# A change to a kernel

A Trainium2 kernel in raw Bass. Each change is traced through the code before it is run; then its result is given, and at the end why.

## The inputs

From the reference program:

~~~python
kernel_name = 'mk_seq_preln_d1_jaxref_r4_b359d8'
~~~

The reference program's inputs, by name, type and shape:

~~~text
L0_attn_x: float32 [16, 512, 256]
L0_attn_W_attn: float32 [256, 768]
L0_attn_b_attn: float32 [768]
L0_attn_W_proj: float32 [256, 256]
L0_attn_b_proj: float32 [256]
L0_ffn_ln_scale: float32 [256]
L0_ffn_ln_bias: float32 [256]
L0_ffn_gate_w: float32 [8, 256]
L0_ffn_Wg: float32 [8, 256, 512]
L0_ffn_Wu: float32 [8, 256, 512]
L0_ffn_Wd: float32 [8, 512, 256]
L0_ffn_sWg: float32 [256, 512]
L0_ffn_sWu: float32 [256, 512]
L0_ffn_sWd: float32 [512, 256]
~~~

## The kernel

This version passes the check below. Parts that the changes do not touch are left out, as marked.

~~~python
from contextlib import ExitStack
import numpy as np
import concourse.bass as bass
from concourse import mybir
F32 = mybir.dt.float32
F32R = mybir.dt.float32r
F16 = mybir.dt.float16
BF16 = mybir.dt.bfloat16
I32 = mybir.dt.int32
ALU = mybir.AluOpType
ACT = mybir.ActivationFunctionType
AX_X = mybir.AxisListType.X
# ... lines 13 to 30 left out
def build(nc, x, w_attn, b_attn, w_proj, b_proj, ln_scale, ln_bias, gate_w, Wg, Wu, Wd, sWg, sWu, sWd, rope, out):
# ... lines 32 to 45 left out
    TILES = NTOK // P
# ... lines 47 to 64 left out
    with ExitStack() as ctx:
# ... lines 66 to 133 left out
        y = sb_a("y", [P, 2, C], F32)
        y_t = sb_a("y_t", [P, 2, 2, P], F32)
        xres = sb_a("xres", [P, NT, C], F32)
        x1 = sb_a("x1", [P, 2, 2, C], F32)
        st6b = sb_a("st6b", [P, 2, 6], F32)
        mvb = sb_a("mvb", [P, 2, 2], F32)
        rstdb = sb_a("rstdb", [P, 2], F32)
        xf = sb_a("xf", [P, 2, C], F32)
        xhl = sb_a("xhl", [P, 2, 2, 2, C], F16)
        ctx_a.close()
        wbuf = sb("wbuf", [P, (E + 1) * SLOT], F16)
        wraw = wbuf[:].bitcast(F32).rearrange("p (s n) -> p s n", s=E + 1)
        xrow = sb("xrow", [P, GATHERED, 2 * C], F16)
        xt = sb("xt", [P, 2, 2 * CC, P], F16)
        sg = sb("sg", [P, 2, HID], F32)
        hb = sb("hb", [P, HID], F32)
        hth = sb("hth", [P, HC, P], F16)
        htl = sb("htl", [P, HC, P], F16)
        xt2 = sb("xt2", [P, 2, 2 * CC, 2 * P], F16)
        hb2 = early[:, 0:2 * HID].rearrange("p (h n) -> p h n", h=2)
        hth2, htl2 = (early[:, 2 * HID * k:2 * HID * (k + 1)].bitcast(F16).rearrange(
            "p (a c n) -> p a c n", a=2, c=HC) for k in (1, 2))
        ysb = sb("ysb", [P, ROWS_AHEAD, C], F32)
        x1t = sb("x1t", [P, 2, C], F32)
        spare = wbuf[:, (E - 1) * SLOT:]
        lrow = spare[:, 0:4 * 4 * 2 * C].rearrange("p (a t n) -> p a t n", a=4, t=4)
        xtl = spare[:, 4 * 4 * 2 * C:4 * 4 * 2 * C + 2 * 2 * 2 * CC * P].rearrange(
            "p (a t c n) -> p a t c n", a=2, t=2, c=2 * CC)
        zero_h = sb("zero_h", [P, 2 * C], F16)
        ones_b = sb("ones_b", [P, P], BF16)
        before_b = sb("before_b", [P, P], BF16)
        rvar = sb("rvar", [P, 2, TILES], F32)
        rhalf = sb("rhalf", [P, TILES], F32)
        lg = sb("lg", [P, TILES, E], F32)
        lg2 = sb("lg2", [P, TILES, E], F32)
        tmp = sb("tmp", [P, TILES, E], F32)
        oh = sb("oh", [P, 2, TILES, E], F32)
        sel = sb("sel", [P, TILES, E], BF16)
        m12 = sb("m12", [P, 4, TILES], F32)
        rw = sb("rw", [P, 6, TILES], F32)
        iota_e = sb("iota_e", [P, E], F32)
        iota_j = sb("iota_j", [P, TILES], F32)
        iota_u = sb("iota_u", [1, UNITS], F32)
        iota_s = sb("iota_s", [1, SINGLE], F32)
        incl = sb("incl", [P, E, TILES], F32)
        zeros = sb("zeros", [P, TILES], F32)
        nblk = sb("nblk", [P, 10, E], F32)
        one_from = sb("one_from", [P, 1], F32)
        slot_f = sb("slot_f", [P, 2, TILES], F32)
        slot_i = sb("slot_i", [P, 2, TILES], I32)
        row_i = sb("row_i", [P, 3, 2, TILES], I32)
        dest_i = sb("dest_i", [P, TILES, 2], I32)
        tok_w = sb("tok_w", [P, TILES, 2, 2], I32)
        tok_rows = sb("tok_rows", [P, BLOCKS, 2], I32)
        no_tok = sb("no_tok", [P, BLOCKS, 2], I32)
        row_w = sb("row_w", [P, BLOCKS], F32)
        unit_cmp = sb("unit_cmp", [1, UNITS, E - 1], F32)
        unit_f = sb("unit_f", [1, UNITS], F32)
        unit_off = sb("unit_off", [1, UNITS], I32)
        one_cmp = sb("one_cmp", [1, SINGLE, E - 1], F32)
        one_f = sb("one_f", [1, 3, SINGLE], F32)
        spilt = sb("spilt", [1, 1], F32)
        dbl_new = sb("dbl_new", [1, DBL, E - 1], F32)
        dbl_first = sb("dbl_first", [1, DBL], F32)
        blk_f = sb("blk_f", [1, DBL, 2], F32)
        blk_turn = sb("blk_turn", [1, 2 * DBL], F32)
        blk_wait = sb("blk_wait", [1, 2 * DBL], I32)
        ps_g, ps_u, ps_h, ps_x, ps_z, ps_l = bank[0], bank[1], bank[2], bank[3], bank[4], bank[5]
        ps_x16 = ps_x[:].bitcast(F16)
        ps_lx = [bank[k][:].bitcast(F16) for k in (6, 7)]
        ps_r = bank[6:8]
        ps_gate, ps_up, ps_down = (bank[0], bank[2]), (bank[1], bank[5]), (bank[4], bank[6])
        names = ("k_filled const_in w_in x_in0 x_in1 res_in ops0 ops1 qks0 qks1 "
                 "pool_const attn_w qk_topped biascols scales_done "
                 "xn_done shift_done xnT_in xh_done xl_done qk_in qkh_done qkl_done v_in v_done "
                 "s_in max_done m_in m_done mrow_in t_in exp_done sel_done pv_in o_done "
                 "ot_in y_done yT_in yT_done pr_in x1_done xb_done "
                 "var_done rstd_done varb_done rstdb_done xf_done hi_done lo_done "
                 "x1_out0 x1_out1 xhl_out0 xhl_out1 dve_link pool_link "
                 "shw_in shsplit_done misc_in bconst row_in0 row_in1 rowg0 rowg1 rowg2 rowg3 rowg4 rowg5 rowg6 rowg7 x1t_in0 x1t_in1 w_exp "
                 "xT_in xt_done g_in sg_done u_in h_done hT_in hh_done hl_done yp_in y_out "
                 "y_st0 y_st1 lg_in top_in topped wmax_done whi_done wlo_done gprep gsum "
                 "stats_taken x1_taken route_var route_rstd exp_in exp_out sel_ready ranks_in slots_done "
                 "zero_st scattered rows_in blk_done added0 added1 added2 added3 spare_st "
                 "lrow_in0 lrow_in1 lrow_in2 lrow_in3 lxT_in lxt_done0 lxt_done1 row_w_done "
                 "weights_done pool_passed sp_passed dve_passed").split()
        S = {n: sem(n) for n in names}
        ops_in = [S["ops0"], S["ops1"]]
        qk_stored = [S["qks0"], S["qks1"]]
        x_loaded = [S["x_in0"], S["x_in1"]]
        x1_stored = [S["x1_out0"], S["x1_out1"]]
        xhl_stored = [S["xhl_out0"], S["xhl_out1"]]
        XN_BANK, QK_BANK, V_BANK = (ps_q, ps_y), (ps_s[0], ps_s[1], ps_o, ps_q), ps_t
        EXP_AT, RANKS_AT = 15, 16
        LAG, MAXIMA, M_ROWS, M_SP, O_OUT = 8, 0, 1, 2, 3
        MIX = (0, 2, 2, 3)
        XN_T, XN_HIGH, XN_LOW = ((0, 1), (0, 2)), ((0, 1), (0, 2)), ((0, 1), (0, 3))
        QK, QK_HIGH = ((0, 4), (1, 4), (2, 4), (3, 1)), ((1, 0), (2, 0), (3, 0), (3, 4))
        QK_LOW = ((1, 0), (2, 0), (3, 0), (0, 1))
        V_PROJ, V_PROJ_B, VALUES = ((1, 2), (2, 1)), ((1, 3), (2, 1)), ((1, 3), (2, 3))
        QK_STORE, QK_LOAD = ((2, 3), (0, 2)), ((2, 3), (0, 3))
        STATS, VARIANCE, RSTD, SHIFT = ((1, 0), (1, 2)), (1, 4), (1, 4), (2, 1)
        NORMALISE = ((2, 2), (2, 3), (2, 3), (3, 3))
        O_T = ((1, 4), (2, 2), (3, 2), (0, 1))
        DIVIDE = ((2, 1), (2, 2), (3, 2), (0, 2))
        Y_T, Y_OUT = ((2, 3), (0, 3)), ((3, 1), (0, 4))
        PROJ, PROJ_B = ((3, 3), (1, 1)), ((3, 4), (1, 1))
        X_BIAS = ((1, 4), (3, 2), (3, 2), (3, 2))
        X1, X1_STATS, X1_VARIANCE = ((3, 4), (1, 1)), ((0, 0), (1, 2)), ((0, 4), (2, 4))
        RSTD_B, ROWS = ((0, 4), (3, 0)), ((1, 3), (3, 1))
        HIGH, LOW = ((1, 4), (3, 1)), ((2, 0), (3, 3))
        XRES, ROWS_OUT = (1, 2), ((2, 1), (3, 4))
        PREP_MAX, PREP_TOP, PREP_SCALE, PREP_SUM = (0, 4), (1, 0), (1, 1), (1, 1)
        PREP_HIGH, PREP_LOW = ((1, 2), (1, 3), (1, 4)), ((1, 3), (1, 4), (2, 0))
        def head_lag(table, j):
            return 0 if table[j] >= O_T[0] else 1
        def half_lag(j, *tables):
            lag, before = head_lag(PROJ_B, j), PROJ_B[j]
            for table in tables:
                lag += table[j] < before
                before = table[j]
            assert lag < 2
            return lag
        STEPS = (X1, X1_STATS, X1_VARIANCE, RSTD_B, ROWS, HIGH, LOW, ROWS_OUT)
        def heads_here(at, table, b, prev, prev2):
            return [(j, b - 1 - head_lag(table, j)) for j in range(len(table))
                    if table[j] == at and (prev2 if head_lag(table, j) else prev)]
        def halves_here(at, table, b, prev, prev2):
            before = STEPS[:[table is t for t in STEPS].index(True) + 1]
            return [(j, b - 1 - half_lag(j, *before)) for j in range(2)
                    if table[j] == at and (prev2 if half_lag(j, *before) else prev)]
        def batches(engine, body):
            full = dict(cur=True, prev=True, prev2=True, nxt=True, nxt2=True)
            body(0, 0, **{**full, "prev": False, "prev2": False})
            body(1, 1, **{**full, "prev2": False})
            body(2, 0, **full)
            for b in range(3, NB - 3):
                body(b, b % 2, **full)
            body(NB - 3, 1, **full)
            body(NB - 2, 0, **{**full, "nxt2": False})
            body(NB - 1, 1, **{**full, "nxt2": False, "nxt": False})
            body(NB, 0, cur=False, prev=True, prev2=True, nxt=False, nxt2=False)
            body(NB + 1, 1, cur=False, prev=False, prev2=True, nxt=False, nxt2=False)
        row_loaded = [S["row_in0"], S["row_in1"]]
        row_gathered = [S[f"rowg{k}"] for k in range(GATHERED)]
        y_added = [S[f"added{k}"] for k in range(ROWS_AHEAD)]
        y_stored = [S["y_st0"], S["y_st1"]]
        x1_loaded = [S["x1t_in0"], S["x1t_in1"]]
        lrow_loaded = [S[f"lrow_in{k}"] for k in range(4)]
        LQ = TILES // 4
        LOGITS_END = LQ // 2
        ROUTE_END = 22
        MAX_END = ROUTE_END + 3 * E
        SPLIT_AT = TILES - 2 * E
        LOADS_AT = ROUTE_END - 3 * (E // 2)
        N_SH = TILES
        N_ALL = TILES + BLOCKS
        def shared_blocks(engine, body, beside=None, first=None, second=None, middle=None, link=None, links=0):
            for n in range(4):
                body(n, n % 2, n // 2, n > 0, True)
            with engine.Fori(2, LOGITS_END // 2) as i:
                for k in range(2):
                    body(2 * i + k, k, i, True, True)
            for n in range(LOGITS_END, ROUTE_END):
                body(n, n % 2, n // 2, True, False)
                if beside:
                    beside(n)
            before = link.n if link else 0
            with engine.Fori(0, E // 2) as i:
                if link:
                    link.base = i * links
                for k in range(6):
                    body(6 * i + (ROUTE_END + k), k % 2, 3 * i + (ROUTE_END + k) // 2, True, False)
                    if first:
                        first(2 * i + k // 3, k % 3)
            if link:
                assert link.n - before == links, link.n - before
                link.base, link.n = 0, before + E // 2 * links
            for n in range(MAX_END, SPLIT_AT):
                body(n, n % 2, n // 2, True, False)
            if middle:
                middle()
            pieces = ((0, 1), (2,), (3, 4), (5,))
            with engine.Fori(0, E // 2 - 1) as i:
                for k in range(4):
                    body(4 * i + (SPLIT_AT + k), k % 2, 2 * i + (SPLIT_AT + k) // 2, True, False)
                    if second:
                        for m in pieces[k]:
                            second(2 * i + m // 3, m % 3)
            for k in range(4):
                n = TILES - 4 + k
                body(n, n % 2, n // 2, True, False)
                if second:
                    for m in pieces[k]:
                        second(E - 2 + m // 3, m % 3)
        def unit_size(u):
            return 0 if u < 0 or u >= UNITS else 2 if u < DBL else 1
        def routed_units(engine, body):
            for u in range(4):
                body(u, 2 * u, 2 * u, 0, [unit_size(u + k) for k in (-1, 0, 1)])
            with engine.Fori(1, DBL // 4 - 1) as i:
                for k in range(4):
                    body(4 * i + k, 8 * i + 2 * k, 2 * k, i, [2, 2, 2])
            for u in range(DBL - 4, UNITS):
                first = 2 * u if u < DBL else 2 * DBL + u - DBL
                body(u, first, first % GATHERED, first // GATHERED, [unit_size(u + k) for k in (-1, 0, 1)])
        def slot_parity(u, slot):
            return u % 2 if isinstance(u, int) else slot // 2 % 2
        def slot_of(slot, turn, step):
            at = slot + step
            return at % GATHERED, turn + at // GATHERED
        def power_scale(dve, link, r):
            link.link(dve, nc.vector.tensor_scalar(top[:, r], top[:, r], 1e-9, None, ALU.max))
            link.link(dve, nc.vector.tensor_scalar(top[:, r].bitcast(I32), top[:, r].bitcast(I32), 0x7F800000,
                                                   None, ALU.bitwise_and))
            link.link(dve, nc.vector.reciprocal(inv[:, r], top[:, r]))
            link.link(dve, nc.vector.tensor_scalar(wsc[:, r], inv[:, r], 2.0 ** 14, None, ALU.mult))
        def scale_columns(dve, link, r):
            power_scale(dve, link, r)
            nc.vector.tensor_scalar(silu_s[:, r:r + 1], top[:, r, 0:1], 2.0 ** -25, None, ALU.mult)
            nc.vector.tensor_scalar(h_s[:, r:r + 1], inv[:, r, 0:1], 2.0 ** -28, None, ALU.mult)
            link.link(dve, nc.vector.scalar_tensor_tensor(out=y_s[:, r:r + 1], in0=top[:, r, 0:1],
                                                          scalar=2.0 ** -11, in1=top[:, r, 1:2],
                                                          op0=ALU.mult, op1=ALU.mult))
            link.link(dve, nc.vector.tensor_tensor(y_s[:, r:r + 1], y_s[:, r:r + 1], top[:, r, 2:3], ALU.mult))
            nc.vector.tensor_copy(wsc[:, r, 3:4], wsc[:, r, 0:1]).then_inc(S["wlo_done" if r == 0 else "top_in"], 1)
        MATS = ((WG, CC * HID), (WU, CC * HID), (WD, HC * C))
        block = ctx.enter_context(nc.Block())
        @block.sync
        def _(sp):
            def load_x(b, par):
                sp.dma_start(x_in[:, par], xv[b]).then_inc(x_loaded[par], 16)
            def store_qk(n, par, j):
                sp.wait_ge(S["qkl_done"], 4 * n + 2 * j + 2)
                sp.sem_inc(S["sp_passed"], 1)
                if some(LOADS * (n - 1)):
                    sp.wait_ge(ops_in[j], LOADS * (n - 1))
                    sp.sem_inc(S["sp_passed"], 1)
# ... lines 372 to 374 left out
            def load_qk(n, par, j, third, a):
                if third == a == 0:
                    sp.wait_ge(qk_stored[j], 32 * n + 32)
                    sp.sem_inc(S["sp_passed"], 1)
                    if some(UN * (4 * (n - 2) + 2 * j + 2)):
                        sp.wait_ge(S["t_in"], UN * (4 * (n - 2) + 2 * j + 2))
                        sp.sem_inc(S["sp_passed"], 1)
# ... lines 382 to 385 left out
            def load_shift(G, par, g):
                sp.wait_ge(S["m_done"], G + 1)
                sp.sem_inc(S["sp_passed"], 1)
# ... lines 389 to 414 left out
            def store_half(b, j):
                sp.wait_ge(S["lo_done"], 2 * b + j + 1)
                sp.sem_inc(S["sp_passed"], 1)
# ... lines 418 to 420 left out
            def body(b, par, cur, prev, prev2, nxt, nxt2):
                if nxt2:
                    sp.wait_ge(S["xn_done"], b + 1)
                    sp.sem_inc(S["sp_passed"], 1)
                    load_x(b + 2, par)
                for g in range(NG):
                    G = 4 * b + g
                    has1 = (cur or g < 1) and (prev or g >= 1)
                    for s in range(UN):
# ... lines 430 to 439 left out
                                load_qk(n, npar, j, piece // 2, piece % 2)
                        if prev and (g, s) == XRES:
                            if some(2 * (b - 1)):
                                sp.wait_ge(S["x1_done"], 2 * (b - 1))
                                sp.sem_inc(S["sp_passed"], 1)
                            sp.dma_start(xres[:], xv[b - 1]).then_inc(S["res_in"], 16)
                        for j, bp in halves_here((g, s), ROWS_OUT, b, prev, prev2):
                            store_half(bp, j)
            batches(sp, body)
            sp.wait_ge(S["lo_done"], 2 * NB)
            for stored in (*x1_stored, *xhl_stored):
                sp.wait_ge(stored, 16 * NB)
            def rows(n, par):
                if some(n - 1):
                    sp.wait_ge(S["xT_in"], n - 1)
                    sp.sem_inc(S["sp_passed"], 1)
                sp.dma_start(xrow[:, par], xhl_d[bass.ds(n * P, P), :]).then_inc(row_loaded[par], 16)
            def residual_rows(n, par):
                if some(n - 1):
                    sp.wait_ge(S["y_out"], n - 1)
                    sp.sem_inc(S["sp_passed"], 1)
                sp.dma_start(x1t[:, par], x1_d[bass.ds(n * P, P), :]).then_inc(x1_loaded[par], 16)
            def logit_rows(q, buf):
                if some(2 * q - 6):
                    sp.wait_ge(S["lxT_in"], 2 * q - 6)
                    sp.sem_inc(S["sp_passed"], 1)
                sp.dma_start(lrow[:, buf], xhl_d[bass.ds(q * 4 * P, 4 * P), :].rearrange("(t p) n -> p t n", p=P)
                             ).then_inc(lrow_loaded[buf], 16)
            rows(0, 0)
            logit_rows(0, 0)
            rows(1, 1)
            logit_rows(1, 1)
            residual_rows(0, 0)
            logit_rows(2, 2)
            logit_rows(3, 3)
            sp.wait_ge(S["bconst"], 1)
            sp.dma_start(tok_d.rearrange("(p n) o -> p (n o)", p=P), no_tok[:].rearrange("p n o -> p (n o)")
                         ).then_inc(S["zero_st"], 16)
            sp.dma_start(xhl_d[NTOK:, :], zero_h[:]).then_inc(S["spare_st"], 16)
            sp.dma_start(out[NTOK:, :], zero_h[:].bitcast(F32)).then_inc(S["spare_st"], 16)
            def body(n, par, half, prev, with_logits):
                if not isinstance(n, int) or n < TILES - 2:
                    rows(n + 2, par)
                if not isinstance(n, int) or n < TILES - 1:
                    residual_rows(n + 1, 1 - par)
                if prev:
                    sp.wait_ge(S["y_out"], n)
                    sp.sem_inc(S["sp_passed"], 1)
                    sp.dma_start(out[bass.ds((n - 1) * P, P), :], ysb[:, 1 - par]).then_inc(y_stored[1 - par], 16)
                if with_logits:
                    logit_rows(2 * n + 4, 2 * par)
                    logit_rows(2 * n + 5, 2 * par + 1)
            def load_matrix(e, k):
                if some(48 * e + 16 * k):
                    sp.wait_ge(S["w_exp"], 48 * e + 16 * k)
                    sp.sem_inc(S["sp_passed"], 1)
                (off, n), src = MATS[k], (Wg, Wu, Wd)[k]
                dst = wraw[:, bass.ds(e + 1, 1), off // 2:off // 2 + n]
                w = src[bass.ds(e, 1)].rearrange("o (c p) n -> p (o c) n", p=P)
                sp.dma_start(dst.rearrange("p o (c n) -> p (o c) n", n=w.shape[2]), w).then_inc(S["w_exp"], 16)
            for n in range(2):
                body(n, n, 0, n > 0, True)
            with sp.Fori(1, LOGITS_END // 2 - 1) as i:
                for k in range(2):
                    body(2 * i + k, k, i, True, True)
            for n in range(LOGITS_END - 2, ROUTE_END):
                body(n, n % 2, n // 2, True, False)
                if 0 <= n - LOADS_AT < 3 * (E // 2):
                    load_matrix((n - LOADS_AT) // 3, (n - LOADS_AT) % 3)
            with sp.Fori(0, E // 4) as i:
                for k in range(6):
                    body(6 * i + (ROUTE_END + k), k % 2, 0, True, False)
                    load_matrix(2 * i + (E // 2 + k // 3), k % 3)
            with sp.Fori(E // 4, E // 2) as i:
                for k in range(6):
                    body(6 * i + (ROUTE_END + k), k % 2, 0, True, False)
            for n in range(MAX_END, SPLIT_AT):
                body(n, n % 2, 0, True, False)
            with sp.Fori(0, E // 2 - 1) as i:
                for k in range(4):
                    body(4 * i + (SPLIT_AT + k), k % 2, 0, True, False)
            for n in range(TILES - 4, TILES):
                if n == TILES - 1:
                    sp.wait_ge(S["scattered"], 32 * TILES)
                    sp.dma_start(tok_rows[:].rearrange("p n o -> p (n o)"), tok_d.rearrange("(p n) o -> p (n o)", p=P)
                                 ).then_inc(S["rows_in"], 16)
                body(n, n % 2, 0, True, False)
            n = TILES - 1
            sp.wait_ge(S["y_out"], n + 1)
            sp.dma_start(out[n * P:(n + 1) * P, :], ysb[:, n % 2]).then_inc(y_stored[n % 2], 16)
        @block.gpsimd
        def _(pool):
            link = Count(S["pool_link"])
            nc.gpsimd.memset(wa[:, 2, :], 0.0).then_inc(S["pool_const"], 1)
            link.link(pool, nc.gpsimd.memset(ident[:], 0.0))
            link.link(pool, nc.gpsimd.affine_select(
                out=ident[:], in_=ident[:], compare_op=ALU.not_equal, fill=1.0, base=0,
                pattern=[[-1, P]], channel_multiplier=1))
            nc.gpsimd.tensor_copy(ident_h[:], ident[:])
            nc.gpsimd.memset(one[:], 1.0)
            nc.gpsimd.memset(ones_f[:], 1.0)
            nc.gpsimd.memset(neghalf[:], -0.5).then_inc(S["pool_const"], 1)
            link.link(pool, nc.gpsimd.memset(mask[:], 0.0))
            link.link(pool, nc.gpsimd.memset(pick[:], 0.0))
            for half in range(2):
                rows = slice(64 * half, 64 * half + 64)
                for i in range(2):
                    link.link(pool, nc.gpsimd.affine_select(
                        out=mask[rows, i], in_=mask[rows, i], compare_op=ALU.is_ge, fill=MASKED, base=0,
                        pattern=[[-1, 64]], channel_multiplier=1))
                link.link(pool, nc.gpsimd.affine_select(
                    out=mask[rows, 1], in_=mask[rows, 1], compare_op=ALU.not_equal, fill=MASKED, base=-63,
                    pattern=[[0, 64]], channel_multiplier=1))
                link.link(pool, nc.gpsimd.affine_select(
                    out=pick[rows, 0, 0:64], in_=pick[rows, 0, 0:64], compare_op=ALU.not_equal, fill=1.0, base=0,
                    pattern=[[-1, 64]], channel_multiplier=1))
                link.link(pool, nc.gpsimd.affine_select(
                    out=pick[rows, 1, 0:64], in_=pick[rows, 1, 0:64], compare_op=ALU.not_equal, fill=1.0, base=-63,
                    pattern=[[0, 64]], channel_multiplier=1))
                link.link(pool, nc.gpsimd.affine_select(
                    out=pick[rows, 1, 64:127], in_=pick[rows, 1, 64:127], compare_op=ALU.not_equal, fill=1.0, base=0,
                    pattern=[[-1, 63]], channel_multiplier=1))
            nc.gpsimd.sem_inc(S["pool_const"], 1)
            pool.wait_ge(S["pool_const"], 3)
            def input_rstd(n):
                pool.wait_ge(S["var_done"], n + 1)
                pool.sem_inc(S["pool_passed"], 1)
                nc.gpsimd.tensor_tensor(rstd[:], mv[:, :, 1], neghalf[:], ALU.pow).then_inc(S["rstd_done"], 1)
            input_rstd(0)
            pool.wait_ge(S["attn_w"], 1)
            nc.gpsimd.partition_all_reduce(qk_top[:], qk_max[:], P, RMAX).then_inc(S["qk_topped"], 1)
            input_rstd(1)
            def residual_rstd(bp, j):
                pool.wait_ge(S["varb_done"], 2 * bp + j + 1)
                pool.sem_inc(S["pool_passed"], 1)
                nc.gpsimd.tensor_tensor(rstdb[:], mvb[:, :, 1], neghalf[:, 0:2],
                                        ALU.pow).then_inc(S["rstdb_done"], 1)
            def select(G, u, half):
                pool.wait_ge(S["exp_done"], UN * G + u + 1)
                pool.sem_inc(S["pool_passed"], 1)
                bankv = prob[:, half, u]
                if u < 2:
                    blocks = [bankv[:, :, 0:P]]
                elif u < 4:
                    blocks = [bankv[:, :, 0:P], bankv[:, :, 384:512]]
                else:
                    blocks = [bankv.rearrange("p a (s n) -> p (a s) n", n=P)[:, 0:8:2, :]]
                for v in blocks:
                    last = nc.gpsimd.affine_select(out=v, in_=v, compare_op=ALU.is_ge, fill=0.0, base=0,
                                                   pattern=[[0, v.shape[1]], [1, P]], channel_multiplier=-1)
                last.then_inc(S["sel_done"], 1)
            def body(b, par, cur, prev, prev2, nxt, nxt2):
                for g in range(NG):
                    G = 4 * b + g
                    has1 = (cur or g < 1) and (prev or g >= 1)
                    has2 = (cur or g < 2) and (prev or g >= 2)
                    for s in range(UN):
                        if s >= LAG - UN and has1:
                            select(G - 1, s + UN - LAG, (g - 1) % 2)
                        elif s < LAG - UN and has2:
                            select(G - 2, s + 2 * UN - LAG, g % 2)
                        if prev:
                            for t in range(NT):
                                if (g, s) == X_BIAS[t]:
                                    if t == 0:
                                        pool.wait_ge(S["const_in"], 48)
                                        pool.wait_ge(S["res_in"], 16 * b)
                                        pool.sem_inc(S["pool_passed"], 1)
                                    last = nc.gpsimd.tensor_tensor(xres[:, t], xres[:, t], bpb[:], ALU.add)
                                    if t == NT - 1:
                                        last.then_inc(S["xb_done"], 1)
                        if nxt2:
                            if (g, s) == RSTD:
                                input_rstd(b + 2)
                        for j, bp in halves_here((g, s), RSTD_B, b, prev, prev2):
                            residual_rstd(bp, j)
                        if not cur and prev and (g, s) == PREP_TOP:
                            pool.wait_ge(S["gprep"], 1)
                            nc.gpsimd.partition_all_reduce(top[:, 1:3, :], top[:, 1:3, :], P, RMAX
                                                           ).then_inc(S["topped"], 1)
            batches(pool, body)
            pool.wait_ge(S["lo_done"], 2 * NB)
            for stored in (*x1_stored, *xhl_stored):
                pool.wait_ge(stored, 16 * NB)
            nc.gpsimd.memset(rhalf[:], -0.5)
            nc.gpsimd.memset(zero_h[:], 0.0)
            nc.gpsimd.memset(no_tok[:, :, 1], 0)
            nc.gpsimd.iota(no_tok[:, :, 0], [[0, BLOCKS]], base=NTOK, channel_multiplier=1).then_inc(S["bconst"], 1)
            nc.gpsimd.memset(ones_b[:], 1.0)
            nc.gpsimd.memset(zeros[:], 0.0)
            nc.gpsimd.iota(iota_e[:], [[1, E]], base=0, channel_multiplier=0, allow_small_or_imprecise_dtypes=True)
            nc.gpsimd.iota(iota_j[:], [[P, TILES]], base=0, channel_multiplier=0,
                           allow_small_or_imprecise_dtypes=True)
            for k in range(2):
                nc.gpsimd.iota(tok_w[:, :, k, 0], [[P, TILES]], base=0, channel_multiplier=1)
            link.link(pool, nc.gpsimd.memset(before_b[:], 1.0))
            link.link(pool, nc.gpsimd.affine_select(out=before_b[:], in_=before_b[:], compare_op=ALU.is_gt,
                                                    fill=0.0, base=0, pattern=[[1, P]], channel_multiplier=-1))
            nc.gpsimd.iota(blk_turn[:], [[16, 2 * DBL // ROWS_AHEAD], [0, ROWS_AHEAD]], base=0, channel_multiplier=0,
                           allow_small_or_imprecise_dtypes=True)
            nc.gpsimd.iota(iota_s[:], [[1, SINGLE]], base=0, channel_multiplier=0,
                           allow_small_or_imprecise_dtypes=True)
            nc.gpsimd.iota(iota_u[:, DBL:], [[1, SINGLE // 2], [0, 2]], base=DBL, channel_multiplier=0,
                           allow_small_or_imprecise_dtypes=True)
            nc.gpsimd.iota(iota_u[:, 0:DBL], [[1, DBL]], base=0, channel_multiplier=0,
                           allow_small_or_imprecise_dtypes=True).then_inc(S["bconst"], 1)
            pool.wait_ge(S["bconst"], 2)
            pool.wait_ge(S["route_var"], 1)
            nc.gpsimd.tensor_tensor(rvar[:, 1], rvar[:, 0], rhalf[:], ALU.pow).then_inc(S["route_rstd"], 1)
            pool.wait_ge(S["zero_st"], 16)
# ... lines 650 to 655 stand in the diff
                        in_=tok_w[:, t, k, :], in_offset=None).then_inc(S["scattered"], 16)
            for t in range(BEFORE_MAX):
                scatter(t)
            pool.wait_ge(S["wmax_done"], 3 * E)
            nc.gpsimd.partition_all_reduce(top[:, 0, 0:3], run3[:], P, RMAX).then_inc(S["topped"], 1)
            for t in range(BEFORE_MAX, TILES):
                scatter(t)
            pool.wait_ge(S["rows_in"], 16)
            pool.wait_ge(S["spare_st"], 32)
            pool.wait_ge(S["blk_done"], 1)
            def gather(k):
                used = N_SH + k - GATHERED + 1
                pool.wait_ge(S["xT_in"], max(used, N_SH))
                pool.sem_inc(S["pool_passed"], 1)
                pool.indirect_dma_start(
                    out=xrow[:, k % GATHERED], out_offset=None, in_=xhl_d,
                    in_offset=bass.IndirectOffsetOnAxis(ap=tok_rows[:, k, 0:1], axis=0),
                ).then_inc(row_gathered[k % GATHERED], 16)
            def add(k):
                if k > 1:
                    pool.wait_ge(y_added[(k - 2) % ROWS_AHEAD], 16 * ((k - 2) // ROWS_AHEAD) + 16)
                    pool.sem_inc(S["pool_passed"], 1)
                if k > 0:
                    before = 16 * ((k - 1) // ROWS_AHEAD) + 16
                    if ROWS_AHEAD < k < 2 * DBL:
                        before = pool.value_load(blk_wait[0:1, k - 1:k], min_val=16, max_val=16 * BLOCKS)
                    pool.wait_ge(y_added[(k - 1) % ROWS_AHEAD], before)
                    pool.sem_inc(S["pool_passed"], 1)
                pool.wait_ge(S["y_out"], N_SH + k + 1)
                pool.sem_inc(S["pool_passed"], 1)
                pool.indirect_dma_start(
                    out=out, out_offset=bass.IndirectOffsetOnAxis(ap=tok_rows[:, k, 0:1], axis=0),
                    in_=ysb[:, k % ROWS_AHEAD], in_offset=None, compute_op=ALU.add
                ).then_inc(y_added[k % ROWS_AHEAD], 16)
            for k in range(GATHERED):
                gather(k)
            for par in range(2):
                pool.wait_ge(y_stored[par], 16 * (TILES // 2))
            for k in range(0, BLOCKS, 2):
                for t in range(k, k + 2):
                    if t + GATHERED < BLOCKS:
                        gather(t + GATHERED)
                for t in range(k, k + 2):
                    add(t)
            for k in range(ROWS_AHEAD):
                pool.wait_ge(y_added[k], 16 * (BLOCKS // ROWS_AHEAD))
        @block.scalar
        def _(act):
            def normalise(n, par, t):
                if t == 0:
                    act.wait_ge(S["shift_done"], n + 1)
                    if some(2 * n):
                        act.wait_ge(S["xnT_in"], 2 * n)
                last = nc.scalar.activation(xn[:, t], x_in[:, par, t], ACT.Identity, bias=shift[:, t:t + 1],
                                            scale=rstd[:, t:t + 1])
                if t == NT - 1:
                    last.then_inc(S["xn_done"], 1)
            def xn_high(n, c, src=ps_q):
                act.wait_ge(S["xnT_in"], 2 * n + c + 1)
                if some(4 * n):
                    act.wait_ge(S["qk_in"], 4 * n)
                nc.scalar.copy(xh[:, c, :], src[:]).then_inc(S["xh_done"], 1)
            def qk_high(n, i, src=ps_q):
                act.wait_ge(S["qk_in"], 4 * n + i + 1)
                if some(32 * n):
                    act.wait_ge(qk_stored[i // 2], 32 * n)
                nc.scalar.activation(qkh[:, i, :], src[:], ACT.Identity,
                                     bias=bcol[:, i:i + 1]).then_inc(S["qkh_done"], 1)
            def prologue():
                act.wait_ge(S["pool_const"], 3)
                for t in range(NT):
                    normalise(0, 0, t)
                for c in range(2):
                    xn_high(0, c, XN_BANK[c])
                act.wait_ge(S["scales_done"], 1)
                for i in range(4):
                    qk_high(0, i, QK_BANK[i])
                for t in range(NT):
                    normalise(1, 1, t)
            prologue()
            exp_by = act.alloc_register("exp_by")
            act.reg_load(exp_by, exp_scale[0:1, 0:1].bitcast(I32))
            def exponentials(G, u, half):
                if u == 0 and some(G - 1):
# ... lines 740 to 873 left out
        def _(dve):
# ... lines 875 to 884 left out
            def variance(n):
                dve.wait_ge(S["stats_taken"], n + 1)
                dve.sem_inc(S["dve_passed"], 1)
# ... lines 888 to 1014 left out
            def residual_variance(bp, j):
                dve.wait_ge(S["x1_taken"], 2 * bp + j + 1)
                dve.sem_inc(S["dve_passed"], 1)
# ... lines 1018 to 1150 left out
            def weigh():
# ... lines 1152 to 1158 left out
                V.tensor_tensor(tok_w[:, :, 0, 1].bitcast(F32), rw[:, 1], rw[:, 0], ALU.mult)
                V.tensor_tensor(tok_w[:, :, 1, 1].bitcast(F32), rw[:, 2], rw[:, 0], ALU.mult
# ... lines 1161 to 1207 left out
            def experts_of_units():
# ... lines 1209 to 1229 left out
                V.scalar_tensor_tensor(out=blk_wait[:, 0:2 * DBL - 1], in0=flags[:, 1:], scalar=16.0,
                                       in1=blk_turn[:, 0:2 * DBL - 1], op0=ALU.mult, op1=ALU.add
                                       ).then_inc(S["blk_done"], 1)
# ... lines 1233 to 1284 left out
            def first(e, k):
# ... lines 1286 to 1292 left out
                nc.vector.sem_inc(S["wmax_done"], 1)
# ... lines 1294 to 1314 left out
            dve.wait_ge(S["rows_in"], 16)
# ... lines 1316 to 1347 left out
        def _(pe):
# ... lines 1349 to 1659 left out
            pe.wait_ge(S["blk_done"], 1)
# ... lines 1661 to 1744 left out
~~~

## The check

Each version is built for the chip and then run in the instruction-level simulator with its race detector on. The run must end, and the outputs must be finite and agree with the reference within bounds. A version can fail by a data race, a semaphore race, a deadlock, NaN or inf, wrong values, a read of memory that it has not written, or a refusal by the build. The simulator fills memory that was never written with NaN and refuses most reads of bytes that still belong to an earlier tile. The race detector takes semaphore waits and drains, with what follows from them, as order. Queue order serves between TensorE's matmuls and transposes, except in the row-tile case below; on another engine it does not order a compute instruction's write after an earlier compute instruction's read, whatever the distance. It also counts as data races, when nothing orders them, two engines on one PSUM bank and 32-partition quadrant, reads included; two matmuls from different row tiles of one tiling mode into one bank and quadrant; and two Pool instructions in which different Q7 cores both read or both write the same 16 partitions, the cores being counted from each operand's start partition. A wait on an engine's compute instruction covers its earlier compute instructions. Most reads of SBUF or PSUM bytes last written under another tensor's name are refused, padding included.

## Change 1, to the kernel above

~~~diff
--- before.py
+++ after.py
@@ -650,6 +650,8 @@
             pool.wait_ge(S["slots_done"], 1)
             pool.wait_ge(S["weights_done"], 1)
             def scatter(t):
+                if t > 2:
+                    pool.wait_ge(S["scattered"], 32 * (t - 2))
                 for k in range(2):
                     pool.indirect_dma_start(
                         out=tok_d, out_offset=bass.IndirectOffsetOnAxis(ap=dest_i[:, t, k:k + 1], axis=0),
~~~

### Trace

1. The only hunk is inside `def scatter(t)` on the Pool queue. It adds `if t > 2: pool.wait_ge(S["scattered"], 32 * (t - 2))` ahead of the loop that issues two indirect DMAs per `t`. It touches semaphore `scattered` and no buffer, PSUM bank, shape or index.

2. Who increments `scattered`? The printed line is `in_=tok_w[:, t, k, :], in_offset=None).then_inc(S["scattered"], 16)`, under `for k in range(2)`. Each `t` therefore adds 2 × 16 = 32. The other printed use is on the sync engine: `sp.wait_ge(S["scattered"], 32 * TILES)`, which is the full total of both scatter loops, `range(BEFORE_MAX)` and `range(BEFORE_MAX, TILES)`. That agrees with 32 per trip. No clear of it is printed.

3. Can the new wait hang?
   - At trip `t`, trips 0 to t-1 have been issued, which promises 32·t.
   - t = 0, 1, 2: no wait. t = 3: the threshold is 32, with 96 issued. t = 10: 256, with 320 issued. t = TILES-1: 32·(TILES-3), with 32·(TILES-1) issued.
   - The threshold is always 64 below what the queue has already issued, so the DMAs in flight reach it with no help from this queue.
   - Between the two loops, `pool.wait_ge(S["wmax_done"], 3 * E)` and the `partition_all_reduce` leave the count alone. VectorE raises `wmax_done` in `first`; its printed lines show no dependence on `scattered`. SP's wait for 32·TILES needs only the last trips to be issued, and they are. No cycle appears in the printed lines.

4. Which increments can meet the wait? Take t = 3.
   - Six DMAs have been issued: (0,0), (0,1), (1,0), (1,1), (2,0), (2,1). Nothing earlier on this queue waited for any of them, so all six may be in flight, each owing 16.
   - The wait asks for 32. It is intended to mean that (0,0) and (0,1) have landed.
   - Could (1,0) and (2,1) supply it? All six are on the Pool queue. The Trainium skill's DMA page says that the engines taking part finish independently, each posting its own +1, and that nothing orders DMAs across the 16 engines. So 32 can be made of a mixture of the 96 pending counts, with (0,0) still short.

5. Does a middle trip tidy this up?
   - At t = 10 the wait is for 256, with 320 issued. Passing it at t = 9 required 224 of 288. Neither value is the full issued count, so no trip ever settles which DMAs are complete.
   - The same DMA page warns of exactly this shape: two DMAs in flight on one semaphore let a later DMA's early completions fill an earlier one's count, and it advises one semaphore per in-flight slot.
   - Here four DMAs may remain outstanding on one semaphore when the wait passes, so different increments can meet every new threshold.

6. How does the rest of the kernel use such waits?
   - `load_matrix` waits `w_exp` at 48e+16k, equal to everything issued so far.
   - The adds are spread over `y_added[k % ROWS_AHEAD]`, and the gathers over `row_gathered[k % GATHERED]`.
   - `spare_st` is waited at 32 and `const_in` at 48.
   - In `add`, the lower value that `blk_wait` may give had already been reached before DMA k-1 was issued, through the k-2 wait of an earlier trip.
   - These printed DMA waits do not stop part-way through an ambiguous set. The new one does.

7. Is there also a data hazard? The scatters read `tok_w` and `dest_i` and write `tok_d`. Before them stand `slots_done`, `weights_done` and `zero_st` at 16. The reader of `tok_d` waits for the full 32·TILES, which only complete DMAs give. Added waiting removes no ordering, so the values should remain right even when a new wait passes early. Nothing is reused on the strength of the new wait.

8. Is the added instruction legal? `pool.wait_ge` with a Python integer appears throughout this queue, `t` is a Python integer in both loops, and the name `scattered` is in `names`. No build refusal arises, and no space changes.

9. Weighing: there is no hang, no data change and no illegal operand. The fault left is the partial wait on a shared DMA semaphore, first met at t = 3 (32 wanted, 96 issued by six unordered DMAs). It lies in the structure and does not depend on a rare schedule, so the forecast is that the detector reports a semaphore race there. What remains of the doubt is whether it treats one Pool queue's completions as ordered, which the skill's statement does not support.

Verdict before the run: it fails with a semaphore race (chance of passing: 10 in 100).

### Result

The version failed with a semaphore race.

~~~text
SemaphoreRace: Pool (I-3735) waits for semaphore $203 scattered >= 32, which can be met by Pool (I-3717) (incremented it to 16), Pool (I-3720) (incremented it to 32) and also by Pool (I-3729) (incremented it to 80), Pool (I-3732) (incremented it to 96): on hardware the wait may pass after either.
~~~

## Trying a fix

Step 4 found this fault. The wait for 32 is meant to count trip 0, the DMAs that the message records at 16 and 32; trip 2's pair, recorded at 80 and 96, can supply it too. Three semaphores in turn keep the three-trip limit and make every wait count all that was issued.

~~~diff
--- before.py
+++ after.py
@@ -215,5 +215,5 @@
                  "y_st0 y_st1 lg_in top_in topped wmax_done whi_done wlo_done gprep gsum "
                  "stats_taken x1_taken route_var route_rstd exp_in exp_out sel_ready ranks_in slots_done "
-                 "zero_st scattered rows_in blk_done added0 added1 added2 added3 spare_st "
+                 "zero_st scattered0 scattered1 scattered2 rows_in blk_done added0 added1 added2 added3 spare_st "
                  "lrow_in0 lrow_in1 lrow_in2 lrow_in3 lxT_in lxt_done0 lxt_done1 row_w_done "
                  "weights_done pool_passed sp_passed dve_passed").split()
@@ -281,4 +281,5 @@
         x1_loaded = [S["x1t_in0"], S["x1t_in1"]]
         lrow_loaded = [S[f"lrow_in{k}"] for k in range(4)]
+        scattered = [S[f"scattered{k}"] for k in range(3)]
         LQ = TILES // 4
         LOGITS_END = LQ // 2
@@ -521,5 +522,6 @@
             for n in range(TILES - 4, TILES):
                 if n == TILES - 1:
-                    sp.wait_ge(S["scattered"], 32 * TILES)
+                    for k in range(3):
+                        sp.wait_ge(scattered[k], 32 * ((TILES - k + 2) // 3))
                     sp.dma_start(tok_rows[:].rearrange("p n o -> p (n o)"), tok_d.rearrange("(p n) o -> p (n o)", p=P)
                                  ).then_inc(S["rows_in"], 16)
@@ -652,9 +654,10 @@
             def scatter(t):
                 if t > 2:
-                    pool.wait_ge(S["scattered"], 32 * (t - 2))
+                    pool.wait_ge(scattered[t % 3], 32 * (t // 3))
+                    pool.sem_inc(S["pool_passed"], 1)
                 for k in range(2):
                     pool.indirect_dma_start(
                         out=tok_d, out_offset=bass.IndirectOffsetOnAxis(ap=dest_i[:, t, k:k + 1], axis=0),
-                        in_=tok_w[:, t, k, :], in_offset=None).then_inc(S["scattered"], 16)
+                        in_=tok_w[:, t, k, :], in_offset=None).then_inc(scattered[t % 3], 16)
             for t in range(BEFORE_MAX):
                 scatter(t)
~~~

Before trip t, its semaphore has received increments only from t // 3 earlier trips, 32 each, so the wait needs them all; this trip's own increments come after the wait. SP waits for the three full totals, which sum to 32 * TILES. The risks are the two extra semaphores, a left-out use of the old name, and a left-out wait on `pool_passed`. The number $203 leaves room below 256 and the trace saw no other use, so passing is likely. Chance of passing: 91 in 100.

The patched version passed the check.

The run confirms that the race is gone, the kernel ends and its values agree; the patched version was not run on a chip. The patch cures the fault: each trip still waits for the trips at least three before it, now by full counts. It gives up two more semaphores and no part of the change. The room read from $203 was a guess at how semaphores are numbered. The added `pool.sem_inc(S["pool_passed"], 1)` was not tested alone.

## Why change 1 failed

The deciding rule: among DMA increments on one semaphore, one that a wait did not count is safe only when it is ordered after the wait or after the increments that the wait counted. The Trainium skill's DMA page supplies the reason: DMAs in flight on one semaphore finish independently, so an intermediate count does not say which has landed. Before the change, the printed wait on `scattered` asked for the full `32 * TILES`, which leaves no choice.

On a chip the wait could also pass early, but no output should suffer: the change only adds waiting to unthrottled scatters, and the read of `tok_d` still waits for `32 * TILES`. Not run on a chip.

The trace in hindsight. Steps 4 and 5 decided it, and both hold. Step 9's doubt, whether completions on one Pool queue count as ordered, is settled for this wait: the checker does not order the increments of these DMAs on `scattered`. Step 3's absence of a cycle rests partly on left-out VectorE lines. The failing run stopped at the race, but the patched version, with the same three-trip limit, ran to the end with right values. That supports steps 3 and 7; values after an early pass of the original wait were not run.

To carry over. When a throttle wait is added on a DMA semaphore, compare its threshold with everything that may have been issued on that semaphore, by any queue, before the wait passes. If it is lower and the DMAs still pending could make it up, the wait does not say which DMA has landed.
